# A change to a kernel

A Trainium2 kernel in raw Bass. Each change is traced through the code before it is run; then its result is given, and at the end why.

## The inputs

From the reference program:

~~~python
kernel_name = 'mk_gps_d1_gnn_r8_3be802'
~~~

The reference program's inputs, by name, type and shape:

~~~text
x: float32 [1250, 1024]
src: int32 [41250]
dst: int32 [41250]
L0_gnn_rms_w: float32 [1024]
L0_gnn_W_down: float32 [1024, 256]
L0_gnn_Wl: float32 [256, 256]
L0_gnn_Wr: float32 [256, 256]
L0_gnn_att: float32 [4, 64]
L0_gnn_W_up: float32 [256, 1024]
L0_mix_W_q: float32 [1024, 1024]
L0_mix_W_k: float32 [1024, 1024]
L0_mix_W_v: float32 [1024, 1024]
L0_ffn_gate_w: float32 [2, 1024]
L0_ffn_w1: float32 [2, 1024, 512]
L0_ffn_b1: float32 [2, 512]
L0_ffn_w2: float32 [2, 512, 1024]
L0_ffn_b2: float32 [2, 1024]
L0_ffn_sw1: float32 [1024, 512]
L0_ffn_sb1: float32 [512]
L0_ffn_sw2: float32 [512, 1024]
L0_ffn_sb2: float32 [1024]
~~~

## The kernel

This version passes the check below. Parts that the changes do not touch are left out, as marked.

~~~python
import numpy as np
import concourse.bass as bass
from concourse import mybir
from contextlib import ExitStack
f32, i32, bf16 = mybir.dt.float32, mybir.dt.int32, mybir.dt.bfloat16
ALU = mybir.AluOpType
ACT = mybir.ActivationFunctionType
AXX = mybir.AxisListType.X
N, D, HID, H, E = 1250, 1024, 256, 4, 41250
DH = HID // H
PR, T = 125, 10
NB, BR = 5, 250
KD = D // 128
G = 10
BLOCKS = E // G
EP = E // PR
QC = -(-(BLOCKS + N) // 128)
SLOTS = QC + T - 1
ROW = 125
ROWS = E // ROW
XLW, XRW = HID + H, HID + 2 * H
SUMW = HID + 2 * H + 1
RING = 4
PER_BUF = -(-G * XLW // SUMW)
BIG = 1.0e30
RNE = 12582912.0
NEG_SLOPE = 0.2
assert NB % 2 == 1 and KD // 2 == NB - 1
assert E == BLOCKS * G == PR * EP == ROWS * ROW and EP % G == 0 and QC == NB * KD + 2
class Steps:
    def __init__(self, eng, sem):
        self.eng, self.sem, self.done, self.turn = eng, sem, 0, 0
    def add(self, ins):
        ins.then_inc(self.sem, 1)
        self.done += 1
    def wait(self):
        self.eng.wait_ge(self.sem, self.turn + self.done)
    def link(self, ins):
        self.add(ins)
        self.wait()
    def enter(self, i, per):
        self.start, self.per, self.done = self.done, per, 0
        self.turn = i * per + self.start
    def leave(self, times):
        assert self.done == self.per, (self.done, self.per)
        self.done, self.turn = self.start + times * self.per, 0
def gps_layer(nc, x, src, dst, rms_w, W_down, Wl, Wr, att, W_up, W_q, W_k, W_v,
              gate_w, w1, b1, w2, b2, sw1, sb1, sw2, sb2, out):
    dram = lambda name, shape, dt=f32: nc.dram_tensor(name, shape, dt, kind="Internal").ap()
# ... lines 50 to 58 left out
    with ExitStack() as ctx:
        sb = lambda name, shape, dt=f32: ctx.enter_context(nc.sbuf_tensor(name, shape, dt))
        sem = lambda name: ctx.enter_context(nc.semaphore(name))
        WT = sb("WT", [128, 3 * KD * D])
        arena = sb("arena", [128, RING * G * XLW + G * HID])
        blk = sb("blk", [128, 6500])
        wraw = sb("wraw", [128, 2, D])
# ... lines 66 to 68 left out
        def third(a, n):
            return WT[:, 2 * KD * D + a:2 * KD * D + a + n]
# ... lines 71 to 75 left out
        shiftA, shiftB, before = (third(7632 + PR * i, PR)[0:PR] for i in range(3))
# ... lines 77 to 85 left out
        XL = arena[:, 0:RING * G * XLW].rearrange("p (r j w) -> p r j w", r=RING, j=G)
        msg = arena[:, RING * G * XLW:].rearrange("p (j f) -> p j f", j=G)
        XB = blk[:, 0:2000].rearrange("p (k r) -> p k r", k=KD)
        KVb = blk[:, 2000:4000].rearrange("p (k r) -> p k r", k=KD)
        QN = blk[:, 4000:6000 + BR]
        Qb = QN[:, 0:2000].rearrange("p (k r) -> p k r", k=KD)
        RH = arena[:, 0:QC * SUMW].rearrange("p (q w) -> p q w", q=QC)
        acc = blk[0:PR, 0:T * SUMW].rearrange("p (t w) -> p t w", t=T)
        RH_END = QC * SUMW
        def lane(a, *shape):
            n = int(np.prod(shape))
            v = arena[:, RH_END + a:RH_END + a + n]
            return v.rearrange("p (j w) -> p j w", w=shape[1]) if len(shape) == 2 else v
        ML = lane(0, QC, H)
        NL = lane(168, QC)
        PF = lane(210, QC + 1)
        FW = lane(254, QC, H)
        BW = lane(422, QC, H)
        FL = lane(590, QC, 9)
        FG = lane(968, QC, 9)
# ... lines 106 to 119 left out
        diff = sb("diff", [128, 128])
        ident = sb("ident", [128, 128])
        ones = sb("ones", [128, 128])
        onesb = sb("onesb", [PR, 128], bf16)
# ... lines 124 to 145 left out
        TAB = sb("TAB", [128, QC, 2 * G], i32)
        idx = sb("idx", [128, RING, G], i32)
        XR = sb("XR", [128, RING, XRW])
        bcol = sb("bcol", [128, 6], i32)
        tab_rows = sb("tab_rows", [128, 6, 2 * G], i32)
        ncol = sb("ncol", [128, RING], i32)
        pen = sb("pen", [128, RING, G])
        sc = sb("sc", [128, RING, G, H])
        mx = sb("mx", [128, H])
        oo = sb("oo", [128, 2, HID])
        MR = sb("MR", [128, QC, H])
        DN = sb("DN", [128, QC, H])
# ... lines 158 to 160 left out
        gwd = sb("gwd", [128, KD])
        b1s = sb("b1s", [128, 12])
        b2s = sb("b2s", [128, 3, KD])
        vb = sb("vb", [128, 2, BR])
        sq = sb("sq", [128, 2, 2 * BR])
        laneT = sq[:, :, :].rearrange("p a b -> p (a b)")[0:H, 0:774].rearrange("p (a l) -> p a l", a=6)
        part = sq[:, :, :].rearrange("p a b -> p (a b)").rearrange("p (k r) -> p k r", k=4)
        msk = vb[:, :, :]
        hot = vb[:, :, :].rearrange("p a b -> p (a b)")[:, 0:3 * PR].rearrange("p (k n) -> p k n", k=3)
        nrm = sb("nrm", [128, ROWS])
        gacc = sb("gacc", [128, KD])
        gpart = sb("gpart", [128, KD])
        flat = lambda t: t.rearrange("p a b -> p (a b)")
        src_sb = flat(oo[0:PR, :, :])[:, 0:EP].bitcast(i32)
        dst_sb = flat(vb[0:PR, :, :])[:, 0:EP].bitcast(i32)
        heads = nrm[:, 0:ROWS]
        heads_i = flat(sq[0:1, :, :])[:, 0:ROWS].bitcast(i32)
        slot_c = flat(sq[0:1, :, :])[:, ROWS:ROWS + SLOTS * (T - 1)].rearrange("p (s t) -> p s t", t=T - 1)
        hitA, hitB = (flat(XR[0:PR, :, :])[:, 420 * i:420 * i + 420].bitcast(bf16).rearrange("p (t q) -> p t q", t=T)
                      for i in range(2))
        yrow = [blk[0:PR, 5000:5000 + D].rearrange("p (k d) -> p k d", k=2),
                XR[0:PR, :, :].rearrange("p a b -> p (a b)")[:, 0:D].rearrange("p (k d) -> p k d", k=2)]
        ps = [ctx.enter_context(nc.psum_tensor(f"ps{i}", [128, 512], f32)) for i in range(8)]
        consts = sem("consts"); dv = sem("dv"); pl = sem("pl"); passed = sem("passed")
        ld_small = sem("ld_small"); ld_edges = sem("ld_edges"); ld_x = sem("ld_x"); ld_wd = sem("ld_wd")
        tab_ready = sem("tab_ready"); tab_stored = sem("tab_stored")
        heads_f = sem("heads_f"); heads_bc = sem("heads_bc"); rows_wanted = sem("rows_wanted")
        rows_here = sem("rows_here"); first_edges = sem("first_edges"); next_edges = sem("next_edges")
        unaligned = sem("unaligned"); unaligned_sums = sem("unaligned_sums"); hits = sem("hits")
        group_counts = sem("group_counts"); index_ready = sem("index_ready")
        wd_ready = sem("wd_ready"); var_ready = sem("var_ready"); std_ready = sem("std_ready")
        xn_ready = sem("xn_ready"); xT_pe = sem("xT_pe"); xT_act = sem("xT_act"); xT_dve = sem("xT_dve")
        xT_stored = sem("xT_stored"); hT_pe = sem("hT_pe"); hT_act = sem("hT_act"); lr_pe = sem("lr_pe")
        lr_act = sem("lr_act"); tabs_ready = sem("tabs_ready"); tabs_stored = sem("tabs_stored")
        w_ld = [sem("w_ld0"), sem("w_ld1")]
        wv_ld = [sem("wv_ld0"), sem("wv_ld1")]; half_pe = sem("half_pe"); half_act = sem("half_act")
        w_pe = sem("w_pe"); w_act = sem("w_act")
        tab_here = [sem(f"tab_here{k}") for k in range(6)]; edges_ready = sem("edges_ready")
        xl_here = [sem(f"xl_here{r}") for r in range(RING)]
        scores = sem("scores"); exps = sem("exps"); mul_act = sem("mul_act"); part_sums = sem("part_sums"); sums = sem("sums"); o_ready = sem("o_ready")
        o_stored = [sem("o_stored0"), sem("o_stored1")]
        xb_here = sem("xb_here"); kvq_pe = sem("kvq_pe"); sq_act = sem("sq_act")
        kv_dve = sem("kv_dve"); sq_pe = sem("sq_pe"); norm_act = sem("norm_act")
        block_dve = sem("block_dve"); q_stored = sem("q_stored")
        stats_stored = sem("stats_stored"); nodes_stored = sem("nodes_stored"); lanes_here = sem("lanes_here")
        ends_ready = sem("ends_ready"); ends_T = sem("ends_T"); carry_ready = sem("carry_ready")
        carry_back = sem("carry_back"); shift_ready = sem("shift_ready"); factor_act = sem("factor_act")
        factors_ready = sem("factors_ready"); factors_stored = sem("factors_stored")
        factors_here = sem("factors_here"); o_here = sem("o_here"); xl2_here = sem("xl2_here")
        hot_ready = sem("hot_ready"); apart = sem("apart"); rh_ready = sem("rh_ready"); slot_pe = sem("slot_pe"); acc_zero = sem("acc_zero"); slot_dve = sem("slot_dve")
        self_ready = sem("self_ready"); self_act = sem("self_act"); gnn_ready = sem("gnn_ready")
        gT_pe = sem("gT_pe"); gT_dve = sem("gT_dve")
        ff_w = sem("ff_w"); ff_small = sem("ff_small")
        xrow_here = sem("xrow_here"); q_here = sem("q_here"); slices_dve = sem("slices_dve"); x1_pe = sem("x1_pe"); x1_dve = sem("x1_dve"); mean_pe = sem("mean_pe")
        cen_dve = sem("cen_dve"); sqr_act = sem("sqr_act"); var_pe = sem("var_pe"); dev_act = sem("dev_act")
        x2_dve = sem("x2_dve"); gate_pe = sem("gate_pe"); mask_dve = sem("mask_dve"); h_pe = sem("h_pe")
        h_dve = sem("h_dve"); h_act = sem("h_act"); y_pe = sem("y_pe"); y_dve = sem("y_dve")
        yT_pe = sem("yT_pe"); yr_act = sem("yr_act"); yr_dve = sem("yr_dve"); out_stored = [sem("out_stored0"), sem("out_stored1")]
        block = ctx.enter_context(nc.Block())
        def alone(eng, s, value):
            eng.wait_ge(s, value)
            eng.sem_inc(passed)
        def chunk_of(slot, tile):
            return nc.s_assert_within(slot - tile, 0, QC - 1, skip_runtime_bounds_check_because=
                                      "tile t takes the slots from (its first chunk) + t up to (the next tile's) + t")
        @block.sync
        def _(sp):
            for s in (q_stored, *o_stored, *out_stored):
                sp.sem_inc(s)
            sp.dma_start(heads_i, dst[::ROW].rearrange("(a r) -> a r", a=1), allow_slow_non_contiguous=True).then_inc(ld_edges, 16)
            sp.dma_start(src_sb, src.rearrange("(p e) -> p e", p=PR)).then_inc(ld_edges, 16)
            sp.dma_start(dst_sb, dst.rearrange("(p e) -> p e", p=PR)).then_inc(ld_edges, 16)
            def load_w(r, W, to, done):
                sp.dma_start(to, W[bass.ds(r * 128, 128), :]).then_inc(done, 16)
            def load_rows_of_x(b):
                if b:
                    sp.wait_ge(ld_x, 16 * b)
                sp.dma_start(x_all[:, bass.ds(2 * b, 2), :], x[bass.ds(b * BR, BR), :].rearrange("(t p) d -> p t d", p=PR)).then_inc(ld_x, 16)
            for k in range(2):
# ... lines 240 to 264 left out
            def row_block(b, more_x=False, more_w=False):
                sp.wait_ge(xT_act, 2 * b + 2)
                sp.wait_ge(xT_dve, 2 * b + 2)
                sp.dma_start(xnT_d[bass.ds(b, 1)].rearrange("a p f -> (a p) f"),
                             xnTb.rearrange("p k r -> p (k r)")).then_inc(xT_stored, 16)
                if more_x:
                    load_rows_of_x(b + 3)
                if more_w:
                    for k in range(2):
                        alone(sp, half_pe, 4 * b + 2 * k + 2)
                        load_w(2 * b + 2 + k, W_q, raw[:, k, :], w_ld[k])
            def store_tables(b):
                alone(sp, tabs_ready, b + 1)
                rows = bass.ds(b * BR, BR)
                sp.dma_start(xl_tab[rows, :].rearrange("(t p) w -> p t w", p=PR), XLs[:, bass.ds(2 * b, 2), :]).then_inc(tabs_stored, 16)
                sp.dma_start(xr_tab[rows, :].rearrange("(t p) w -> p t w", p=PR), XRs[:, bass.ds(2 * b, 2), :]).then_inc(tabs_stored, 16)
# ... lines 281 to 299 left out
            def load_x(b):
                sp.dma_start(XB.rearrange("p k r -> p (k r)"),
                             xnT_d[bass.ds(b, 1)].rearrange("a p f -> (a p) f")).then_inc(xb_here, 16)
            def store_maxima(q):
                alone(sp, scores, q + 1)
                sp.dma_start(m_d[bass.ds(q * 128, 128), :],
                             MR[:, bass.ds(q, 1), :].rearrange("p a h -> p (a h)")).then_inc(stats_stored, 16)
            def store_sums(q, e):
                alone(sp, o_ready, 2 + q + 1)
                sp.dma_start(o_d[bass.ds(q, 1)].rearrange("a p f -> (a p) f"), oo[:, e % 2, :]).then_inc(o_stored[e % 2], 16)
            def edge_block(b, more):
                for e in range(KD):
                    store_sums(KD * b + e, e)
                    store_maxima(KD * b + e + 2)
                    if e == KD - 2 and more:
                        alone(sp, kvq_pe, 1 + KD * b + KD)
                        load_x(b + 1)
                alone(sp, norm_act, 1 + b + 1)
                sp.dma_start(q_d[bass.ds(b, 1)].rearrange("a p f -> (a p) f"), QN).then_inc(q_stored, 16)
            load_x(0)
            store_maxima(0)
            store_maxima(1)
            with sp.Fori(0, NB - 1) as b:
                edge_block(b, True)
            edge_block(NB - 1, False)
            sp.wait_ge(stats_stored, 16 * QC)
            sp.wait_ge(nodes_stored, 16)
            sp.dma_start(ML, m_d.rearrange("(l j) h -> l j h", j=QC)).then_inc(lanes_here, 16)
            sp.dma_start(NL, n_d.rearrange("(l j) a -> l (j a)", j=QC)).then_inc(lanes_here, 16)
            def load_sums(a, z):
                sp.dma_start(RH[:, a:z, 0:HID], o_d[a:z].rearrange("q p f -> p q f")).then_inc(o_here, 16)
            sp.wait_ge(o_stored[0], 1 + 16 * (QC // 2 - 1))
            sp.wait_ge(o_stored[1], 1 + 16 * (QC // 2 - 1))
            load_sums(2 * PER_BUF, QC - 2)
            store_sums(QC - 2, 0)
            load_sums(0, PER_BUF - 1)
            store_sums(QC - 1, 1)
            sp.wait_ge(o_stored[0], 1 + 16 * (QC // 2))
            sp.wait_ge(o_stored[1], 1 + 16 * (QC // 2))
            load_sums(PER_BUF - 1, 2 * PER_BUF)
            load_sums(QC - 2, QC)
            sp.wait_ge(q_stored, 1 + 16 * NB)
            sp.dma_start(XL2, xl_tab.rearrange("(t p) w -> p t w", p=PR)).then_inc(xl2_here, 16)
            sp.wait_ge(factors_ready, 1)
            sp.dma_start(f_d.rearrange("(l j) w -> l j w", j=QC), FL).then_inc(factors_stored, 16)
            sp.wait_ge(factors_stored, 16)
            sp.dma_start(FG, f_d.rearrange("(q p) w -> p q w", p=128)).then_inc(factors_here, 16)
            sp.dma_start(wraw[:, :, :], W_up.rearrange("(k p) d -> p k d", p=128)).then_inc(ff_w, 16)
            sp.wait_ge(kvq_pe, 1 + NB * KD)
            for e, w in enumerate((w1[0], w1[1], sw1)):
                sp.dma_start(w1s[:, e], w.rearrange("(k p) h -> p k h", p=128)).then_inc(ff_w, 16)
            for e, w in enumerate((w2[0], w2[1], sw2)):
                sp.dma_start(w2s[:, e], w.rearrange("(k p) d -> p k d", p=128)).then_inc(ff_w, 16)
            def load_rows(b):
                sp.dma_start(xrow, x[bass.ds(b * BR, BR), :].rearrange("(k p) d -> p k d", p=PR)).then_inc(xrow_here, 16)
            def load_q(b):
                sp.dma_start(qn, q_d[bass.ds(b, 1)].rearrange("a p f -> (a p) f")).then_inc(q_here, 16)
            def store_rows(b):
                for h in range(2):
                    alone(sp, yr_act, 1 + 2 * b + h + 1)
                    alone(sp, yr_dve, 1 + 2 * b + h + 1)
                    sp.dma_start(out[bass.ds(b * BR, BR), h * 512:h * 512 + 512].rearrange("(k p) d -> p k d", p=PR),
                                 yrow[h]).then_inc(out_stored[h], 16)
            sp.wait_ge(slot_dve, 3 + SLOTS)
            load_rows(0)
            load_q(0)
            def load_next(b):
                alone(sp, x1_pe, KD * b + KD)
                load_rows(b + 1)
                alone(sp, slices_dve, 3 * b + 2)
                load_q(b + 1)
            load_next(0)
            with sp.Fori(0, NB - 2) as b:
                load_next(b + 1)
                store_rows(b)
            store_rows(NB - 2)
            store_rows(NB - 1)
            for h in range(2):
                sp.wait_ge(out_stored[h], 1 + 16 * NB)
        @block.gpsimd
        def _(pool):
            g = nc.gpsimd
# ... lines 382 to 393 left out
            with pool.Fori(0, QC // 6) as i:
                at.enter(i, 2 * 6)
                for k in range(6):
                    at.add(g.tensor_copy(bcol[:, k:k + 1], bidx[:, bass.ds(6 * i + k, 1)]))
# ... lines 398 to 408 left out
            def gather(q, e):
                r = e % RING
                alone(pool, sums, q + 1)
                at.add(g.tensor_copy(idx[:, r, :], TAB[:, bass.ds(q, 1), 0:G].rearrange("p a w -> p (a w)")))
                at.add(g.tensor_copy(ncol[:, r:r + 1], nidx[:, bass.ds(q, 1)]))
                alone(pool, pl, at.turn + at.done)
                g.indirect_dma_start(XR[:, r, :], None, xr_tab[:, :],
                                     bass.IndirectOffsetOnAxis(ncol[:, r:r + 1], 0)).then_inc(xl_here[r], 16)
                for j in range(G):
                    g.indirect_dma_start(XL[:, r, j, :], None, xl_tab[:, :],
                                         bass.IndirectOffsetOnAxis(idx[:, r, j:j + 1], 0)).then_inc(xl_here[r], 16)
            with pool.Fori(0, NB) as b:
                at.enter(b, 2 * KD)
                for e in range(KD):
                    gather(KD * b + e, e)
            at.leave(NB)
            gather(NB * KD, 0)
            gather(NB * KD + 1, 1)
            pool.wait_ge(block_dve, 1 + NB)
            pool.wait_ge(q_stored, 1 + 16 * NB)
            g.memset(acc, 0.0).then_inc(acc_zero, 1)
            g.iota(iota_n, pattern=[[1, N]], base=0, channel_multiplier=0, allow_small_or_imprecise_dtypes=True).then_inc(consts, 1)
        @block.scalar
        def _(act):
            for s in (half_act, lr_act, hT_act, w_act, sq_act, norm_act, yr_act, o_ready, o_ready):
                act.sem_inc(s)
            a = nc.scalar
            def transposed_rows(w, i, done):
                for k in range(2):
                    alone(act, w_pe, done + 2 * i + k + 1)
                    for h in range(2):
                        last = a.copy(wt[:, w, 4 * h:4 * h + 4, bass.ds((2 * i + k) * 128, 128)],
                                      ps[2 * k + h][:, :].rearrange("p (k r) -> p k r", k=4))
                    last.then_inc(w_act, 1)
            def half_row(b, c):
                k, h = c // 2, c % 2
                alone(act, half_pe, 4 * b + c + 1)
                a.copy(wt[:, 1, 4 * h:4 * h + 4, bass.ds((2 * b + k) * 128, 128)],
                       ps[7][:, :].rearrange("p (k r) -> p k r", k=4)).then_inc(half_act, 1)
            def deviation(b):
                act.wait_ge(var_ready, b + 1)
                a.activation(vr[:, 1], vr[:, 0], ACT.Sqrt).then_inc(std_ready, 1)
            def copy_rows(b, first=False):
                if not first:
                    alone(act, xT_stored, 16 * b)
                    alone(act, hT_pe, b)
                for k in range(2):
                    act.wait_ge(xT_pe, 4 * b + 2 * k + 1)
                    a.copy(xnTb[:, 0:4, PR * k:PR * k + PR],
                           ps[2 * k][:, 0:4 * PR].rearrange("p (k r) -> p k r", k=4)).then_inc(xT_act, 1)
            def copy_hidden(b):
                alone(act, lr_pe, 1 + 2 * b)
                act.wait_ge(hT_pe, b + 1)
                a.copy(hTb, ps[4][:, 0:2 * BR].rearrange("p (k r) -> p k r", k=2)).then_inc(hT_act, 1)
            def scale_rows(b):
                for k in range(2):
                    alone(act, lr_pe, 1 + 2 * b + k + 1)
                    for to, cut in ((XLs, slice(0, HID)), (XRs, slice(HID, 2 * HID))):
                        last = a.mul(to[:, bass.ds(2 * b + k, 1), 0:HID].rearrange("p a d -> p (a d)"),
                                     ps[5 + k][0:PR, cut], rms[:, bass.ds(b, 1), k])
                    last.then_inc(lr_act, 1)
# ... lines 470 to 477 left out
            def row_block(b, ahead):
                half_row(b, 0)
                copy_hidden(b)
                half_row(b, 1)
                copy_rows(b + 1)
                half_row(b, 2)
                scale_rows(b)
                half_row(b, 3)
                if ahead:
                    deviation(b + 2)
# ... lines 488 to 496 left out
            def weigh(q, e):
                r = e % RING
                act.wait_ge(scores, q + 1)
                a.activation(sc[:, r], sc[:, r], ACT.Exp).then_inc(exps, 1)
                act.wait_ge(exps, q + 1)
                for j in range(G):
                    for h in range(H):
                        m = XL[:, r, j, h * DH:h * DH + DH]
                        last = a.mul(m, m, sc[:, r, j, h:h + 1])
                last.then_inc(mul_act, 1)
            def take_sum(q, e, stored):
                alone(act, o_stored[e % 2], 1 + 16 * stored)
                act.wait_ge(sums, RING + q + 1)
                a.copy(oo[:, e % 2, :], ps[5 + e % 2][:, 0:HID]).then_inc(o_ready, 1)
            weigh(0, 0)
            weigh(1, 1)
            with act.Fori(0, NB) as b:
                for e in range(KD):
                    u, k = KD * b + e, e % 2
                    take_sum(u, e, 4 * b + e // 2)
                    if e == 0:
                        alone(act, block_dve, 1 + b)
                        alone(act, q_stored, 1 + 16 * b)
                    if e >= 2:
# ... lines 521 to 548 left out
            def squares(b, odd):
                act.wait_ge(cen_dve, b + 1)
                a.activation(sqT, x2T[odd], ACT.Square).then_inc(sqr_act, 1)
            def deviations(b, first=False):
                if not first:
                    alone(act, x2_dve, b)
                act.wait_ge(var_pe, b + 1)
                a.activation(nrm[:, 0:BR], ps[2][:, 0:BR], ACT.Sqrt, bias=eps[:, :]).then_inc(dev_act, 1)
# ... lines 557 to 578 left out
        def _(dve):
            for s in (block_dve, kv_dve, slot_dve, slot_dve, slot_dve, y_dve, yr_dve):
                dve.sem_inc(s)
            v = nc.vector
            at = Steps(dve, dv)
            TT, TS, STT, RED = v.tensor_tensor, v.tensor_scalar, v.scalar_tensor_tensor, v.tensor_reduce
# ... lines 585 to 588 left out
            dve.wait_ge(consts, 5)
            TS(ident[:, :], diff[:, :], 0.0, None, ALU.is_equal)
            TS(shiftA, diff[0:PR, 0:PR], -1.0, None, ALU.is_equal)
            TS(shiftB, diff[0:PR, 0:PR], float(PR - 1), None, ALU.is_equal)
# ... lines 593 to 598 left out
            at.link(TT(cmp1, ps[7][0:PR, None, 0:ROWS].to_broadcast([PR, T, ROWS]),
                       nid[:, :, None].to_broadcast([PR, T, ROWS]), ALU.is_lt))
            at.link(RED(ix[:, 0, 0:T], cmp1, AXX, ALU.add))
            at.link(TS(ix[:, 1, 0:T], ix[:, 0, 0:T], -1.0, 0.0, ALU.add, ALU.max))
            v.tensor_copy(ridx[:, :], ix[:, 1, 0:T]).then_inc(rows_wanted, 1)
# ... lines 604 to 627 left out
            def copy_rows(b):
                for k in range(2):
                    dve.wait_ge(xT_pe, 4 * b + 2 * k + 2)
                    v.tensor_copy(xnTb[:, 4:8, PR * k:PR * k + PR],
                                  ps[2 * k + 1][:, 0:4 * PR].rearrange("p (k r) -> p k r", k=4)).then_inc(xT_dve, 1)
            heads_view = lambda ap: ap.rearrange("p t (h d) -> p t h d", h=H)
            all_t = lambda ap: ap[:, None, :].to_broadcast([PR, 2, HID])
            def tables(b):
                xl, xr = (t[:, bass.ds(2 * b, 2), :] for t in (XLs, XRs))
                alone(dve, lr_act, 1 + 2 * b + 2)
                at.link(TT(tmpX, xl[:, :, 0:HID], all_t(att2[0:PR]), ALU.mult))
                at.link(RED(lin[:, 0], heads_view(tmpX), AXX, ALU.add))
                at.link(TT(tmpX, xr[:, :, 0:HID], all_t(att2[0:PR]), ALU.mult))
                at.link(RED(lin[:, 1], heads_view(tmpX), AXX, ALU.add))
                at.link(TT(tmpX, xr[:, :, 0:HID], xl[:, :, 0:HID], ALU.add))
                at.link(STT(tmpX, tmpX, 0.0, all_t(att8[0:PR]), ALU.max, ALU.mult))
                at.link(RED(lin[:, 2], heads_view(tmpX), AXX, ALU.add))
                at.link(TT(lin[:, 3], lin[:, 0], lin[:, 1], ALU.add))
                at.add(TT(lin[:, 4], lin[:, 2], lin[:, 3], ALU.add))
# ... lines 647 to 658 left out
            v.memset(ix[:, 2, T:], float(E))
            at.link(RED(ix[:, 0, 0:T], cmp1[:, :, 0:ROW], AXX, ALU.add))
            STT(ix[:, 2, 0:T], ix[:, 1, 0:T], float(ROW), ix[:, 0, 0:T], ALU.mult, ALU.add).then_inc(first_edges, 1)
            dve.wait_ge(first_edges, 1)
            first = ix[:, 2, 0:T]
            def floor_div(to, a, d, margin, w):
                at.link(TS(ix[:, w, 0:T], a, 1.0 / d, -margin, ALU.mult, ALU.add))
                at.link(TS(to, ix[:, w, 0:T], RNE, -RNE, ALU.add, ALU.add))
# ... lines 667 to 691 left out
            at.link(TT(slot_c, cols[0:1, 0:SLOTS, None].to_broadcast([1, SLOTS, T - 1]),
                       thr[:, None, :].to_broadcast([1, SLOTS, T - 1]), ALU.is_ge))
            at.link(RED(slot_t[:, :], slot_c, AXX, ALU.add))
            v.tensor_copy(slot_i[:, :], slot_t[:, :])
            dve.wait_ge(group_counts, 1)
            at.link(TT(uns[:, 0], gid[:, :], ps[4][:, QC:2 * QC], ALU.subtract))
            at.link(TS(uns[:, 1], uns[:, 0], BLOCKS - 0.5, None, ALU.is_lt))
            TS(bidx[:, 0:QC], uns[:, 0], float(BLOCKS - 1), None, ALU.min)
            at.link(TT(ngf[:, :], uns[:, 1], ps[4][:, 0:QC], ALU.mult))
            at.link(TS(ngf[:, :], ngf[:, :], -1.0, None, ALU.add))
            TS(nidx[:, :], ngf[:, :], 0.0, None, ALU.max).then_inc(index_ready, 1)
            copy_rows(0)
            dve.wait_ge(tab_stored, 16)
            normalise_rows(1)
            def next_rows(b):
                alone(dve, xT_stored, 16 * b + 16)
                alone(dve, hT_pe, b + 1)
                copy_rows(b + 1)
            with dve.Fori(0, NB - 2) as b:
                at.enter(b, 20)
                next_rows(b)
                normalise_rows(b + 2)
                tables(b)
            at.leave(NB - 2)
            next_rows(NB - 2)
            tables(NB - 2)
            tables(NB - 1)
            def score(q, e, uses):
                r = e % RING
                s = sc[:, r]
                dve.wait_ge(xl_here[r], 16 * (G + 1) * uses)
                at.add(TT(pen[:, r, :], TAB[:, bass.ds(q, 1), G:2 * G].rearrange("p a w -> p (a w)"), ngf[:, bass.ds(q, 1)].to_broadcast([128, G]), ALU.not_equal))
                at.link(TT(msg, XL[:, r, :, 0:HID], XR[:, r, None, 0:HID].to_broadcast([128, G, HID]), ALU.add))
                at.link(STT(msg, msg, 0.0, att8[:, None, :].to_broadcast([128, G, HID]), ALU.max, ALU.mult))
                at.link(RED(s, msg.rearrange("p j (h d) -> p j h d", h=H), AXX, ALU.add))
                at.link(TT(s, s, XL[:, r, :, HID:], ALU.add))
                at.link(TT(s, s, XR[:, r, None, HID:HID + H].to_broadcast([128, G, H]), ALU.add))
                at.link(STT(s, pen[:, r, :, None].to_broadcast([128, G, H]), -BIG, s, ALU.mult, ALU.add))
                at.link(RED(mx[:, :], s.rearrange("p j h -> p h j"), AXX, ALU.max))
                at.link(TT(MR[:, bass.ds(q, 1), :].rearrange("p a h -> p (a h)"), mx[:, :], XR[:, r, HID + H:], ALU.max))
                TT(s, s, MR[:, bass.ds(q, 1), :].to_broadcast([128, G, H]), ALU.subtract).then_inc(scores, 1)
            def message(q, e):
                r = e % RING
                x = XL[:, r, :, 0:HID]
                dve.wait_ge(exps, q + 1)
                at.add(RED(DN[:, bass.ds(q, 1), :].rearrange("p a h -> p (a h)"), sc[:, r].rearrange("p j h -> p h j"),
                            AXX, ALU.add))
                dve.wait_ge(mul_act, q + 1)
                at.link(TT(x[:, 0:5], x[:, 0:5], x[:, 5:10], ALU.add))
                TT(x[:, 0:2], x[:, 0:2], x[:, 2:4], ALU.add).then_inc(part_sums, 1)
            dve.wait_ge(edges_ready, 1)
            score(0, 0, 1)
            score(1, 1, 1)
            message(0, 0)
            with dve.Fori(0, NB) as b:
                at.enter(b, KD * 11 + 3)
                for e in range(KD):
                    u = KD * b + e
                    score(u + 2, e + 2, 2 * b + (e + 2) // RING + 1)
                    message(u + 1, e + 1)
                    if e == 0:
                        alone(dve, block_dve, 1 + b)
                    dve.wait_ge(sq_act, 1 + u + 1)
                    TT(KVb[:, e, :], ps[e % 2][:, 0:BR], vb[:, e % 2, :], ALU.mult).then_inc(kv_dve, 1)
                dve.wait_ge(norm_act, 1 + b + 1)
                at.link(TS(nrm[:, 0:BR], nrm[:, 0:BR], 1e-12, None, ALU.max))
                at.link(v.reciprocal(nrm[:, 0:BR], nrm[:, 0:BR]))
                for e in range(KD):
                    last = STT(KVb[:, e, :], KVb[:, e, :], 1.0, nrm[:, 0:BR], ALU.mult, ALU.mult, accum_out=gpart[:, e:e + 1])
                at.link(last)
                TT(gacc[:, :], gacc[:, :], gpart[:, :], ALU.add).then_inc(block_dve, 1)
            at.leave(NB)
            message(NB * KD + 1, 1)
            at.link(TS(gacc[:, :], gacc[:, :], 1.0 / N, None, ALU.mult))
            dve.wait_ge(lanes_here, 32)
            v.memset(PF[:, 0:1], -BIG)
            v.memset(PF[:, QC:], -BIG)
            v.tensor_copy(ends[:, 2, :], NL[:, 0:1].to_broadcast([128, H]))
            v.tensor_copy(ends[:, 3, :], NL[:, QC - 1:QC].to_broadcast([128, H]))
            TT(edge_pen[:, 0], NL, NL[:, 0:1].to_broadcast([128, QC]), ALU.is_equal)
            TT(edge_pen[:, 1], NL, NL[:, QC - 1:QC].to_broadcast([128, QC]), ALU.is_equal)
            at.link(TT(PF[:, 1:QC], NL[:, 1:QC], NL[:, 0:QC - 1], ALU.is_equal))
            TS(edge_pen, edge_pen, BIG, -BIG, ALU.mult, ALU.add)
            at.link(TS(PF[:, 1:QC], PF[:, 1:QC], BIG, -BIG, ALU.mult, ALU.add))
            for h in range(H):
                v.tensor_tensor_scan(FW[:, :, h], PF[:, 0:QC], ML[:, :, h], -BIG, ALU.add, ALU.max)
                last = v.tensor_tensor_scan(BW[:, ::-1, h], PF[:, 1:QC + 1][:, ::-1], ML[:, ::-1, h], -BIG, ALU.add, ALU.max)
            at.link(last)
            v.tensor_copy(ends[:, 0, :], FW[:, QC - 1, :])
            v.tensor_copy(ends[:, 1, :], BW[:, 0, :]).then_inc(ends_ready, 1)
            dve.wait_ge(ends_T, 1)
            eT = ps[3][0:H, :].rearrange("p (a l) -> p a l", a=4)
            joined, single, sf, sb_ = laneT[:, 0, :], laneT[:, 1, 0:128], laneT[:, 2, :], laneT[:, 3, :]
            lastN = laneT[:, 4, 0:128]
            v.memset(joined, -BIG)
            v.memset(sf[:, 0:1], -BIG)
            v.memset(sb_[:, 128:129], -BIG)
            at.link(v.tensor_copy(lastN, eT[:, 3]))
            TT(single, lastN, eT[:, 2], ALU.is_equal)
            at.link(TT(joined[:, 1:128], lastN[:, 0:127], eT[:, 2, 1:128], ALU.is_equal))
            TS(single, single, BIG, -BIG, ALU.mult, ALU.add)
            at.link(TS(joined[:, 1:128], joined[:, 1:128], BIG, -BIG, ALU.mult, ALU.add))
            TT(laneT[:, 5, 0:128], single, joined[:, 1:129], ALU.add)
            at.link(TT(lastN, single, joined[:, 0:128], ALU.add))
            v.tensor_tensor_scan(sf[:, 1:129], lastN, eT[:, 0], -BIG, ALU.add, ALU.max)
            at.link(v.tensor_tensor_scan(sb_[:, 0:128][:, ::-1], laneT[:, 5, 0:128][:, ::-1], eT[:, 1, ::-1], -BIG, ALU.add, ALU.max))
            TT(lastN, sf[:, 0:128], joined[:, 0:128], ALU.add)
            TT(laneT[:, 5, 0:128], sb_[:, 1:129], joined[:, 1:129], ALU.add).then_inc(carry_ready, 1)
            dve.wait_ge(carry_back, 1)
            at.link(v.tensor_copy(carry.rearrange("p a h -> p (a h)"), ps[4][:, 0:3 * H]))
            wide = lambda ap: ap.to_broadcast([128, QC, H])
            at.link(TT(FW, FW, BW, ALU.max))
            for d in range(2):
                at.link(TT(BW, wide(edge_pen[:, d, :, None]), wide(carry[:, None, d, :]), ALU.add))
                at.link(TT(FW, FW, BW, ALU.max))
            TT(FL[:, :, 0:H], ML, FW, ALU.subtract).then_inc(shift_ready, 1)
            at.link(v.tensor_copy(PF[:, 0:1], carry[:, 2, 0:1]))
            at.link(TS(FL[:, :, 2 * H:], PF[:, 0:QC, None], -0.5, None, ALU.is_lt))
            TT(FL[:, :, H:2 * H], FW, wide(FL[:, :, 2 * H:]), ALU.mult)
            dve.wait_ge(factor_act, 1)
            v.memset(edge_pen[:, 0, 0:1], 0.0).then_inc(factors_ready, 1)
            dve.wait_ge(factors_here, 16)
            dve.wait_ge(o_here, 16 * 4)
            r4 = RH[:, :, 0:HID].rearrange("p q (h d) -> p q h d", h=H)
            TT(RH[:, :, HID:HID + H], DN[:, :, :], FG[:, :, 0:H], ALU.mult)
            v.tensor_copy(RH[:, :, HID + H:], FG[:, :, H:])
            def scale_sums(q, n):
                w = bass.ds(q, n)
                TT(r4[:, w], r4[:, w], FG[:, w, 0:H, None].to_broadcast([128, n, H, DH]), ALU.mult).then_inc(rh_ready, 1)
            def add_slots(i, ahead):
                if ahead:
                    scale_sums(3 * i + 6, 3)
                for k in range(3):
                    s = 3 * i + k
                    t0 = dve.value_load(slot_i[0:1, bass.ds(s, 1)], min_val=0, max_val=T - 1)
                    at_t = acc[:, bass.ds(t0, 1), :].rearrange("p a w -> p (a w)")
                    alone(dve, slot_dve, 3 + s)
                    dve.wait_ge(slot_pe, 3 + s + 1)
                    TT(at_t, at_t, ps[k][0:PR, 0:SUMW], ALU.add).then_inc(slot_dve, 1)
            scale_sums(0, 6)
            dve.wait_ge(acc_zero, 1)
            with dve.Fori(0, QC // 3 - 2) as i:
                add_slots(i, True)
            with dve.Fori(QC // 3 - 2, SLOTS // 3) as i:
                add_slots(i, False)
            dve.wait_ge(slot_dve, 3 + SLOTS)
            has = acc[:, :, SUMW - 1:SUMW]
            wide = lambda ap: ap.to_broadcast([PR, T, H])
            at.link(TS(es[:, 1, :, 0:1], has, -1.0, 1.0, ALU.mult, ALU.add))
            at.link(TT(es[:, 0], esel[:, :, :], wide(es[:, 1, :, 0:1]), ALU.mult))
            at.link(TT(es[:, 1], es[:, 0], acc[:, :, HID + H:HID + 2 * H], ALU.add))
            TT(es[:, 0], esel[:, :, :], es[:, 1], ALU.subtract).then_inc(self_ready, 1)
            dve.wait_ge(self_act, 1)
            dve.wait_ge(xl2_here, 16)
            x4 = XL2[:, :, 0:HID].rearrange("p t (h d) -> p t h d", h=H)
            a4 = acc[:, :, 0:HID].rearrange("p t (h d) -> p t h d", h=H)
            per_head = lambda ap: ap[:, :, :, None].to_broadcast([PR, T, H, DH])
            TT(es[:, 1], es[:, 0], acc[:, :, HID:HID + H], ALU.add)
            at.link(TT(x4, x4, per_head(es[:, 0]), ALU.mult))
            at.link(TS(es[:, 1], es[:, 1], 1e-16, None, ALU.add))
            at.link(v.reciprocal(es[:, 0], es[:, 1]))
# ... lines 853 to 863 left out
            def normalise_q(b, half):
                if half == 0:
                    alone(dve, q_here, 16 * (b + 1))
                    at.link(TS(q_norm, q_norm, 1e-12, None, ALU.max))
                    at.link(v.reciprocal(q_norm, q_norm))
                q = qT[:, 4 * half:4 * half + 4]
                at.link(TT(q, q, q_norm[:, None, :].to_broadcast([128, 4, BR]), ALU.mult))
            def residual(b, odd, e):
                dve.wait_ge(x1_pe, KD * b + e + 1)
                STT(x1T[odd][:, e], qT[:, e], gacc[:, e:e + 1], ps[3 + e % 2][:, 0:BR], ALU.mult, ALU.add).then_inc(x1_dve, 1)
            def add_slices(s):
                at.link(TT(part, s[:, 0:4], s[:, 4:8], ALU.add))
                at.link(TT(part[:, 0:2], part[:, 0:2], part[:, 2:4], ALU.add))
                TT(part[:, 0], part[:, 0], part[:, 1], ALU.add).then_inc(slices_dve, 1)
            def centre(b, odd):
                dve.wait_ge(x1_dve, KD * b + KD)
                add_slices(x1T[odd])
                dve.wait_ge(mean_pe, b + 1)
                TT(x2T[odd], x1T[odd], ps[5][:, None, 0:BR].to_broadcast([128, KD, BR]), ALU.subtract).then_inc(cen_dve, 1)
            def sum_squares(b):
                dve.wait_ge(sqr_act, b + 1)
                add_slices(sqT)
            def normalise(b, odd):
                dve.wait_ge(dev_act, b + 1)
                at.link(v.reciprocal(nrm[:, 0:BR], nrm[:, 0:BR]))
                TT(x2T[odd], x2T[odd], nrm[:, None, 0:BR].to_broadcast([128, KD, BR]), ALU.mult).then_inc(x2_dve, 1)
            def gate_sums(b, odd):
                dve.wait_ge(x2_dve, b + 1)
                at.link(TS(part[:, 0], x2T[odd][:, 0], gwd[:, 0:1], None, ALU.mult))
                for k in range(1, KD):
                    ins = STT(part[:, 0], x2T[odd][:, k], gwd[:, k:k + 1], part[:, 0], ALU.mult, ALU.add)
                    if k < KD - 1:
                        at.link(ins)
                ins.then_inc(slices_dve, 1)
            def masks(b, hidden):
                if hidden is not None:
                    alone(dve, h_dve, hidden)
                dve.wait_ge(gate_pe, b + 1)
                TS(msk[:, 0, :], ps[5][:, 0:BR], 0.0, None, ALU.is_le)
                TS(msk[:, 1, :], ps[5][:, 0:BR], 0.0, None, ALU.is_gt).then_inc(mask_dve, 1)
# ... lines 904 to 937 left out
            with dve.Fori(0, NB // 2) as i:
                at.enter(i, 2 * 16)
                for odd in range(2):
                    feed_forward(2 * i + odd, odd, True)
# ... lines 942 to 944 left out
        def _(pe):
            for s in (kvq_pe, lr_pe, slot_pe, slot_pe, slot_pe, *([sums] * RING)):
                pe.sem_inc(s)
            mm = nc.tensor.matmul
            def chain(out_ap, pairs, start=True, stop=True):
                for n, (l, r) in enumerate(pairs):
                    last = mm(out_ap, l, r, start=start and n == 0, stop=stop and n == len(pairs) - 1)
                return last
# ... lines 953 to 955 left out
            def transpose_row(k, src):
                for c in range(KD):
                    last = nc.tensor.transpose(ps[2 * k + c // 4][:, (c % 4) * 128:(c % 4) * 128 + 128],
                                               src[:, k, c * 128:c * 128 + 128], ident[:, :])
                last.then_inc(w_pe, 1)
            def transpose_half(b, c):
                k, h = c // 2, c % 2
                if h == 0:
                    alone(pe, w_ld[k], 16 * (KD // 2 + b + 1))
                alone(pe, half_act, 1 + 4 * b + c)
                for n in range(4):
                    last = nc.tensor.transpose(ps[7][:, n * 128:n * 128 + 128],
                                               raw[:, k, (4 * h + n) * 128:(4 * h + n) * 128 + 128], ident[:, :])
                last.then_inc(half_pe, 1)
            def transpose_rows(b, first=False):
                for k in range(2):
                    for h in range(2):
                        if h == 0:
                            pe.wait_ge(xn_ready, 2 * b + k + 1)
                            if not first:
                                alone(pe, xT_act, 2 * b)
                                alone(pe, xT_dve, 2 * b)
                        for c in range(4):
                            last = nc.tensor.transpose(ps[2 * k + h][:, c * PR:c * PR + PR],
                                                       wraw[0:PR, k, (4 * h + c) * 128:(4 * h + c) * 128 + 128], ident[0:PR, 0:PR])
                        last.then_inc(xT_pe, 1)
            def hidden(b, h):
                if h == 0:
                    alone(pe, xT_act, 2 * b + 2)
                    alone(pe, xT_dve, 2 * b + 2)
                    alone(pe, hT_act, 1 + b)
                last = chain(ps[4][:, h * BR:h * BR + BR], [(wd[:, k, h * 128:h * 128 + 128], xnTb[:, k, :]) for k in range(KD)])
                if h == 1:
                    last.then_inc(hT_pe, 1)
            def left_right(b):
                alone(pe, hT_act, 1 + b + 1)
                alone(pe, lr_act, 1 + 2 * b)
                for k in range(2):
                    hb = [hTb[:, c, k * PR:k * PR + PR] for c in range(2)]
                    chain(ps[5 + k][0:PR, 0:HID], [(hb[c], wl[:, c, :]) for c in range(2)])
                    chain(ps[5 + k][0:PR, HID:], [(hb[c], wr[:, c, :]) for c in range(2)]).then_inc(lr_pe, 1)
            with pe.Fori(0, KD // 2) as i:
                for k in range(2):
                    alone(pe, w_ld[k], 16 * (i + 1))
                    alone(pe, w_act, 1 + 2 * i)
                    transpose_row(k, raw)
            pe.wait_ge(w_act, 1 + KD)
            transpose_rows(0, first=True)
            pe.wait_ge(first_edges, 1)
            chain(ps[6][0:PR, 0:T], [(shiftA, ix[:, 2, 0:T]), (shiftB, ix[:, 2, 1:T + 1])]).then_inc(next_edges, 1)
            pe.wait_ge(unaligned, 1)
            mm(ps[5][0:PR, 0:T], before, ix[:, 7, 0:T], start=True, stop=True)
            mm(ps[5][0:PR, 16:16 + T], ones[0:PR, 0:PR], ix[:, 7, 0:T], start=True, stop=True).then_inc(unaligned_sums, 1)
            pe.wait_ge(hits, 1)
            chain(ps[4][:, 0:2 * QC], [p for t in range(T) for p in
                  ((stepR[:, t, :], hitA[:, t, :]), (onesb[:, :], hitB[:, t, :]))]).then_inc(group_counts, 1)
            pe.wait_ge(wd_ready, 1)
            pe.wait_ge(index_ready, 1)
            with pe.Fori(0, NB - 1) as b:
                hidden(b, 0)
                transpose_half(b, 0)
                hidden(b, 1)
                transpose_half(b, 1)
                transpose_rows(b + 1)
                transpose_half(b, 2)
                left_right(b)
                transpose_half(b, 3)
            hidden(NB - 1, 0)
            hidden(NB - 1, 1)
            left_right(NB - 1)
            with pe.Fori(0, KD // 2) as i:
                for k in range(2):
                    alone(pe, wv_ld[k], 16 * (i + 1))
                    alone(pe, w_act, 1 + KD + 2 * i + k - 1)
                    transpose_row(k, wraw)
            pe.wait_ge(w_act, 1 + 2 * KD)
            pe.wait_ge(half_act, 1 + 2 * KD)
            def sum_messages(q, e):
                alone(pe, o_ready, 2 + q - 1)
                alone(pe, part_sums, q + 1)
                chain(ps[5 + e % 2][:, 0:HID], [(ident[:, :], XL[:, e % RING, j, 0:HID]) for j in (0, 1, 4)]).then_inc(sums, 1)
            with pe.Fori(0, NB) as b:
                alone(pe, xb_here, 16 * (b + 1))
                for e in range(KD):
                    k = e % 2
                    freed = KD * b + (0 if e < 2 else e - 1)
                    alone(pe, sq_act, 1 + freed)
                    alone(pe, kv_dve, 1 + freed)
                    for w, to in ((0, ps[k][:, 0:BR]), (1, ps[k][:, BR:2 * BR]), (2, ps[2 + k][:, 0:BR])):
                        last = chain(to, [(wt[:, w, c, e * 128:e * 128 + 128], XB[:, c, :]) for c in range(KD)])
                        if w == 0:
                            sum_messages(KD * b + e, e)
                    last.then_inc(kvq_pe, 1)
                    for s in ([e - 1] if e else []) + ([e] if e == KD - 1 else []):
                        alone(pe, sq_act, 1 + KD * b + s + 1)
                        if s == 0:
                            alone(pe, norm_act, 1 + b)
                        last = mm(ps[4][:, 0:2 * BR], ones[:, :], sq[:, s % 2, :], start=s == 0, stop=s == KD - 1)
                        last.then_inc(sq_pe, 1)
            sum_messages(NB * KD, 0)
            sum_messages(NB * KD + 1, 1)
            pe.wait_ge(norm_act, 1 + NB)
            pe.wait_ge(ends_ready, 1)
            for i in range(4):
                last = nc.tensor.transpose(ps[3][0:H, i * 128:i * 128 + 128], ends[:, i, :], ident[:, :])
            last.then_inc(ends_T, 1)
            pe.wait_ge(carry_ready, 1)
            for i, a in enumerate((4, 5, 0)):
                last = nc.tensor.transpose(ps[4][:, i * H:i * H + H], laneT[:, a, 0:128], ident[0:H, 0:H])
            last.then_inc(carry_back, 1)
            def slots(i, scaled):
                alone(pe, rh_ready, scaled)
                for k in range(3):
                    s = 3 * i + k
                    t0 = pe.value_load(slot_i[0:1, bass.ds(s, 1)], min_val=0, max_val=T - 1)
                    alone(pe, slot_dve, 3 + s - 2)
                    alone(pe, hot_ready, s + 1)
                    mm(ps[k][0:PR, 0:SUMW], hot[:, k, :], RH[:, bass.ds(chunk_of(s, t0), 1), :].rearrange("p a w -> p (a w)"), start=True, stop=True).then_inc(slot_pe, 1)
            with pe.Fori(0, QC // 3 - 2) as i:
                slots(i, i + 1)
            with pe.Fori(QC // 3 - 2, SLOTS // 3) as i:
                slots(i, QC // 3 - 1)
            for b in range(NB):
# ... lines 1079 to 1081 left out
                for h in range(2):
                    for k in range(2):
                        last = nc.tensor.transpose(ps[3 + b % 2][:, h * BR + k * PR:h * BR + k * PR + PR],
                                                   acc[:, 2 * b + k, h * 128:h * 128 + 128], ident[0:PR, 0:PR])
                last.then_inc(gT_pe, 1)
            pe.wait_ge(gT_dve, NB)
            pe.wait_ge(ff_w, 16 * 7)
            def residual(b, e, first=False):
                if e >= 2 or not first:
                    alone(pe, x1_dve, KD * b + e - 1)
                to = ps[3 + e % 2]
                cut = slice(e * 128, e * 128 + 128)
                mm(to[:, 0:PR], xrow[:, 0, cut], ident[0:PR, 0:PR], start=True, stop=False)
                mm(to[:, PR:BR], xrow[:, 1, cut], ident[0:PR, 0:PR], start=False, stop=False)
                chain(to[:, 0:BR], [(wraw[:, k, cut], gT[:, k, bass.ds(b * BR, BR)]) for k in range(2)], start=False).then_inc(x1_pe, 1)
            def over_lanes(step, to, weights, done):
                alone(pe, slices_dve, step)
                mm(to[:, 0:BR], weights[:, :], part[:, 0], start=True, stop=True).then_inc(done, 1)
# ... lines 1100 to 1102 left out
            def feed_forward(b, odd, more):
                alone(pe, x2_dve, b + 1)
                alone(pe, y_dve, 1 + KD * b)
                for j in range(12):
# ... lines 1107 to 1109 left out
                    elif j >= 10:
                        alone(pe, h_act, 12 * b + j - 1)
                    chain(ps[j % 2][:, 0:BR], [(w1s[:, x, k, c:c + 128], x2T[odd][:, k]) for k in range(KD)]).then_inc(h_pe, 1)
                    if more and j < KD:
                        if j == 0:
# ... lines 1115 to 1118 left out
                for e in range(KD):
# ... lines 1120 to 1124 left out
                    if e == 0:
                        chain(ps[0][:, 0:BR], steps[:11], stop=False)
                        alone(pe, h_act, 12 * b + 12)
                        chain(ps[0][:, 0:BR], steps[11:], start=False).then_inc(y_pe, 1)
                    else:
                        chain(ps[e % 2][:, 0:BR], steps).then_inc(y_pe, 1)
                    if more and e == 0:
                        variance(b + 1)
                    if more and e == 3:
                        gate(b + 1)
                for h in range(2):
                    alone(pe, y_dve, 1 + KD * b + 4 * h + 4)
                    for k, copied in enumerate((yr_act, yr_dve)):
                        alone(pe, copied, 1 + 2 * b + h)
                        for c in range(4):
                            last = nc.tensor.transpose(ps[6 + k][0:PR, c * 128:c * 128 + 128],
                                                       x1T[odd][:, 4 * h + c, k * PR:k * PR + PR], ident[:, :])
                        last.then_inc(yT_pe, 1)
            pe.wait_ge(xrow_here, 16)
# ... lines 1144 to 1152 left out
_INS = ["x", "src", "dst", "L0_gnn_rms_w", "L0_gnn_W_down", "L0_gnn_Wl", "L0_gnn_Wr", "L0_gnn_att", "L0_gnn_W_up",
        "L0_mix_W_q", "L0_mix_W_k", "L0_mix_W_v", "L0_ffn_gate_w", "L0_ffn_w1", "L0_ffn_b1", "L0_ffn_w2",
        "L0_ffn_b2", "L0_ffn_sw1", "L0_ffn_sb1", "L0_ffn_sw2", "L0_ffn_sb2"]
def kernel(**inputs):
# ... lines 1157 to 1162 left out
    for name in _INS:
        a = _np.ascontiguousarray(inputs[name])
        arrays[f"in_{name}_dram"] = a
        args.append(nc.dram_tensor(f"in_{name}_dram", a.shape, _mybir.dt.from_np(a.dtype), kind="ExternalInput").ap())
    args.append(nc.dram_tensor("out_0_dram", (1250, 1024), _mybir.dt.float32, kind="ExternalOutput").ap())
# ... lines 1168 to 1171 left out
~~~

## The check

Each version is built for the chip and then run in the instruction-level simulator with its race detector on. The run must end, and the outputs must be finite and agree with the reference within bounds. A version can fail by a data race, a semaphore race, a deadlock, NaN or inf, wrong values, a read of memory that it has not written, or a refusal by the build. The simulator fills memory that was never written with NaN and refuses most reads of bytes that still belong to an earlier tile.

## Change 1, to the kernel above

~~~diff
--- before.py
+++ after.py
@@ -197,7 +197,7 @@
         w_pe = sem("w_pe"); w_act = sem("w_act")
         tab_here = [sem(f"tab_here{k}") for k in range(6)]; edges_ready = sem("edges_ready")
         xl_here = [sem(f"xl_here{r}") for r in range(RING)]
-        scores = sem("scores"); exps = sem("exps"); mul_act = sem("mul_act"); part_sums = sem("part_sums"); sums = sem("sums"); o_ready = sem("o_ready")
+        scores = sem("scores"); exps = sem("exps"); mul_act = sem("mul_act"); denominators = sem("denominators"); sums = sem("sums"); o_ready = sem("o_ready")
         o_stored = [sem("o_stored0"), sem("o_stored1")]
         xb_here = sem("xb_here"); kvq_pe = sem("kvq_pe"); sq_act = sem("sq_act")
         kv_dve = sem("kv_dve"); sq_pe = sem("sq_pe"); norm_act = sem("norm_act")
@@ -732,19 +732,15 @@
                 TT(s, s, MR[:, bass.ds(q, 1), :].to_broadcast([128, G, H]), ALU.subtract).then_inc(scores, 1)
             def message(q, e):
                 r = e % RING
-                x = XL[:, r, :, 0:HID]
                 dve.wait_ge(exps, q + 1)
-                at.add(RED(DN[:, bass.ds(q, 1), :].rearrange("p a h -> p (a h)"), sc[:, r].rearrange("p j h -> p h j"),
-                            AXX, ALU.add))
-                dve.wait_ge(mul_act, q + 1)
-                at.link(TT(x[:, 0:5], x[:, 0:5], x[:, 5:10], ALU.add))
-                TT(x[:, 0:2], x[:, 0:2], x[:, 2:4], ALU.add).then_inc(part_sums, 1)
+                RED(DN[:, bass.ds(q, 1), :].rearrange("p a h -> p (a h)"), sc[:, r].rearrange("p j h -> p h j"),
+                    AXX, ALU.add).then_inc(denominators, 1)
             dve.wait_ge(edges_ready, 1)
             score(0, 0, 1)
             score(1, 1, 1)
             message(0, 0)
             with dve.Fori(0, NB) as b:
-                at.enter(b, KD * 11 + 3)
+                at.enter(b, KD * 9 + 3)
                 for e in range(KD):
                     u = KD * b + e
                     score(u + 2, e + 2, 2 * b + (e + 2) // RING + 1)
@@ -762,6 +758,7 @@
                 TT(gacc[:, :], gacc[:, :], gpart[:, :], ALU.add).then_inc(block_dve, 1)
             at.leave(NB)
             message(NB * KD + 1, 1)
+            dve.wait_ge(block_dve, 1 + NB)
             at.link(TS(gacc[:, :], gacc[:, :], 1.0 / N, None, ALU.mult))
             dve.wait_ge(lanes_here, 32)
             v.memset(PF[:, 0:1], -BIG)
@@ -810,6 +807,7 @@
             TT(FL[:, :, H:2 * H], FW, wide(FL[:, :, 2 * H:]), ALU.mult)
             dve.wait_ge(factor_act, 1)
             v.memset(edge_pen[:, 0, 0:1], 0.0).then_inc(factors_ready, 1)
+            dve.wait_ge(denominators, QC)
             dve.wait_ge(factors_here, 16)
             dve.wait_ge(o_here, 16 * 4)
             r4 = RH[:, :, 0:HID].rearrange("p q (h d) -> p q h d", h=H)
@@ -1032,8 +1030,8 @@
             pe.wait_ge(half_act, 1 + 2 * KD)
             def sum_messages(q, e):
                 alone(pe, o_ready, 2 + q - 1)
-                alone(pe, part_sums, q + 1)
-                chain(ps[5 + e % 2][:, 0:HID], [(ident[:, :], XL[:, e % RING, j, 0:HID]) for j in (0, 1, 4)]).then_inc(sums, 1)
+                alone(pe, mul_act, q + 1)
+                chain(ps[5 + e % 2][:, 0:HID], [(ident[:, :], XL[:, e % RING, j, 0:HID]) for j in range(G)]).then_inc(sums, 1)
             with pe.Fori(0, NB) as b:
                 alone(pe, xb_here, 16 * (b + 1))
                 for e in range(KD):
~~~

### Trace

1. Hunks in order.
 - Semaphore list: `part_sums` goes, `denominators` comes; the number of semaphores stays the same.
 - `message`: loses the wait on `mul_act` and both in-place adds on `XL[:, r]`. Its reduction into `DN` now increments `denominators` instead of `dv`.
 - `at.enter`: `KD * 11 + 3` becomes `KD * 9 + 3`.
 - After the last `message`: new `dve.wait_ge(block_dve, 1 + NB)` before `gacc` is scaled.
 - Before the read of `DN`: new `dve.wait_ge(denominators, QC)`.
 - `sum_messages` on the tensor engine: waits on `mul_act` instead of `part_sums`, and chains `range(G)`, ten matmuls, into bank 5 or 6.

2. Names. `part_sums` was incremented in `message` and waited on in `sum_messages`; both printed uses are gone. `denominators` is made in the semaphore list, incremented in `message` and waited on once. The local `x` in `message` was used only by the removed adds, so dropping it leaves no dangling name.

3. Does the step count still satisfy `assert self.done == self.per`? In `score`: the `pen` add is 1, then links for the msg add, the STT, the RED, `s + XL`, `s + XR`, the penalty STT, RED into `mx`, and TT into `MR`: 9 in all. The last TT increments `scores`. `message` now adds 0. The tail of a block has TS, reciprocal and `at.link(last)`: 3. With KD = 8 that is 75, equal to `KD * 9 + 3`. The two scores before the loop give start = 18, and after `at.leave(NB)` the base is 18 + 5·75, which matches the increments made. The count agrees.

4. Total of `denominators`: `message(0)`, then u+1 for u = 0..39 gives 1..40, then `message(NB * KD + 1, 1)` is 41. That is 42 = QC. Only the Vector queue increments it, so `wait_ge(denominators, QC)` can be met only when all 42 have completed. `TT(RH[:, :, HID:HID + H], DN...)` follows that wait, so every column of `DN` is written before it is read.

5. Arithmetic. Formerly slices 5..9 were added to 0..4, then 2,3 to 0,1, and the tensor engine summed slices 0, 1 and 4: all ten slices. Now ten identity matmuls sum j = 0..9 directly. `weigh` multiplies every j and h of `XL[:, r, j, ...]` by `sc`, so all ten are weighted. `chain` sets start at n = 0 and stop at n = 9. The output is 256 fp32 columns, 1 KiB of a 2 KiB bank. Operands are the 128×128 `ident` and 128×256 fp32 slices, the same kinds as before. The sum is the same up to fp32 order.

6. Does the tensor engine read `XL` only after its last writer? The writers are the gather and the ACT in-place multiplies. `last.then_inc(mul_act, 1)` sits on the last of 40 multiplies. The Trainium skill's PSUM page says the ScalarE queue is strict FIFO and that an increment attached to an engine instruction fires on completion, so `mul_act >= q + 1` covers all of `weigh(q)`. For q = 0 it waits for 1, for q = 20 for 21, for q = 41 for 42; ACT increments once per q. The Vector engine no longer writes `XL`, so no second writer is missed.

7. Ring reuse of `XL` and `XR`. `gather(q)` waits for `sums >= q + 1`, with 4 increments up front, hence the sum of q−4. gather(4) needs 5, the sum of q = 0. That sum followed `mul_act` 1, which followed `scores` 1, the last instruction of `score(0)`; all Vector reads of `XL[:, 0]` and `XR[:, 0]` precede it. For gather(41) the value is 42, the sum of q = 37, slot 1. The overwrite is ordered without the Vector engine's old wait.

8. Ring reuse of `sc`: two readers of `sc[:, r]` remain, the ACT multiplies and the `DN` reduction. `score(q + 4)` overwrites it. It first waits on `xl_here[r]`, whose gather waited for the sum of q, hence `mul_act` of q: the ACT reads are done. The `DN` reduction of q now has no `dv` count; is its read finished before the write? It is issued three scores earlier (`message(u + 1)` follows `score(u + 2)`; the overwrite is `score(u + 5)`). The Trainium skill's PSUM page gives the VectorE queue as strict FIFO, and `dv` waits of the scores in between complete instructions issued after the reduction. So the read is over. Its input side waits for `exps >= q + 1`, so it sees the exponentials and not the raw scores.

9. Banks 5 and 6. `sum_messages(0)` starts after `o_ready >= 1`, met by the two increments up front, so does anything else protect the last `scale_rows` read of `ps[5]`? `mul_act` does: ACT runs `scale_rows(NB - 1)` before `weigh(0)`, so the increment covers it; `ps[6]` is covered the same way at q = 1. Later, q needs `o_ready >= q + 1`, meaning `take_sum(q - 2)` has read the bank. The Vector reads of `ps[5]` and `ps[6]` in the index section precede `index_ready`, which the tensor engine waited on.

10. Did `part_sums` carry any other order from Vector to tensor? Tensor writes to `ps[k]` wait on `kv_dve` and `sq_act`; `ps[4]` waits on `norm_act`; the later `ps[3]` transposes wait on `ends_ready`, a Vector increment. None leans on the removed wait.

11. The `gacc` write. `TT(gacc...).then_inc(block_dve, 1)` was formerly followed by a linked add in `message` that ordered it before `TS(gacc...)`. That link is gone; `block_dve` starts at 1 and gets one increment per block, so 1 + NB = 6 means the fifth block's add has completed. The read after write is held by the new wait.

12. Arena reuse at the end. SUMW = 265, so RH spans columns 0..11130, XL 0..10400 and msg 10400..12960. `load_sums(20, 40)` touches 5300..10600, ring slots 2 and 3 (last used by q = 38, 39) and some of msg. SP waits for both `o_stored` at 1 + 16·20, so sums 38 and 39 were read out, and `stats_stored` at 16·42 puts every score behind it. `load_sums(0, 9)` ends at 2385, inside slot 0, after `o_ready` for q = 40. The rest follow q = 41. With the Vector engine's in-place adds out of `XL`, fewer accesses need covering. The lanes at 11130 up lie in msg, also after all scores. The omitted view lines do not touch what changed, as far as the printed code shows.

13. Cycle of waits? Tensor sum(u) needs `weigh(u)`; that needs `score(u)`; that needs gather(u), which needs sum(u−4). ACT runs `weigh(0)` and `weigh(1)` ahead; the later `weigh` calls are in omitted lines and unchanged. Vector waits only became fewer: `message` needs `exps`, which ACT signals before its multiplies. The new waits are on the queue's own earlier increments. No cycle closes.

14. Weighing: no fault found. The riskiest new access is the ten-slice tensor read of `XL`, closed by `alone(pe, mul_act, q + 1)`; next is the reduction outside `dv`, closed by the `dv` waits of the scores in between and `dve.wait_ge(denominators, QC)`. The forecast is that it passes.

Verdict before the run: it passes the check (chance of passing: 90 in 100).

### Result

The version failed with a data race.

~~~text
RaceCondition: Single-core race (core 0)
WRITE(blk) without proper synchronization with prior op WRITE(blk) which is DVE instruction #755, but this WRITE is only synchronized with DVE instructions through #748. The current op is SDMA packets on HWDGE queue of SP (qSPDynamicHW) engines 0,1,2,3,4 (#162 on engine 0).
Prior Instruction I-3530 : DVE TensorScalarPtr out=[dt.float32@blk_set+2500:[[6500, 128], [1, 250]], dt.float32@gpart_set+2:[[8, 128], [1, 1]]] in=[dt.float32@blk_set+2500:[[6500, 128], [1, 250]], 1, dt.float32@nrm_set:[[330, 128], [1, 250]]] op0=AluOpType.mult reverse0=False op1=AluOpType.mult reverse1=False apply_transpose=False is_tensor_scalar_addr=False is_scalar_tensor_tensor=True is_tensor_tensor_scan=False negate_second_output=False 
Current Instruction I-514 :  SP DMACopy wait:S[q_stored]>=81 out=[dt.float32@blk_set+2650:[[6500, 125], [260, 10], [1, 260]]] in=[dt.float32@xl_tab_set:[[260, 125], [32500, 10], [1, 260]]] queue=qSPDynamicHW mode=Copy oob_is_err=True cce_op=AluOpType.bypass single_packet=False ant_dge_precooked=True  update:S[xl2_here]+=16
~~~

## Trying a fix

The message sets SP's load of `XL2` (I-514, `blk` from column 2650, waiting for `q_stored` >= 81) against the Vector `STT` into `KVb` column 2500. That is 2000 + 2·250, so e = 2 of the last block; its columns end at 2750 and overlap `XL2`. Counting back from #755: `STT` e = 0 is #753, reciprocal #752, `TS` #751, last `kv_dve` `TT` #750, `denominators` `RED` #749. So #748 is the `TT` of `score(41)` that raises `scores`. Formerly `message(41)`, after the block's tail, raised `part_sums`, and sum 41, `o_ready` and `o_stored` carried that order to SP. The replacement `alone(pe, mul_act, q + 1)` reaches back only to `scores`. Step 11 restored the lost order for `gacc` alone. SP needs the fifth `block_dve` increment immediately before this load; delaying the tensor sums is unnecessary.

~~~diff
--- before.py
+++ after.py
@@ -340,4 +340,5 @@
             load_sums(QC - 2, QC)
             sp.wait_ge(q_stored, 1 + 16 * NB)
+            sp.wait_ge(block_dve, 1 + NB)
             sp.dma_start(XL2, xl_tab.rearrange("(t p) w -> p t w", p=PR)).then_inc(xl2_here, 16)
             sp.wait_ge(factors_ready, 1)
~~~

`block_dve` starts at 1 and gains one per block. Its value 6 follows `at.link(last)`, so all eight `STT` accesses to `KVb` precede the load. The last increment needs nothing that SP issues after the wait, so no cycle closes, and no later increment exists to miscount. Pool's clearing of `acc` already waits for the same count. Other printed reuses keep Vector waits; the remaining risk is a left-out Scalar line that leaned on `part_sums` through `sums`. Chance of passing: 88 in 100.

The patched version passed the check.

The run confirms that ordering SP's `XL2` load after the last block's Vector tail removes the race; the patched version was not run on a chip. The patch cures the fault and keeps the whole change, with `XL` still summed over ten slices by the tensor engine. The kernel before change 1 already held that load behind the tail of the last block, and what SP issues after the load waits for `factors_ready`, which Vector raises later still. The printed code shows no other place to mend.

## Why change 1 failed

The Trainium skill's page "Trainium Architecture — The Big Picture" says that the engines run in parallel and synchronize only through semaphores. So the `XL2` load needs a chain of waits that starts after the last Vector access to those bytes. `norm_act` cannot start it: Vector runs these STTs only after `norm_act`. Nothing printed orders the pair on a chip either, so late STTs could read or overwrite `XL2` data; whether timing exposes it is not run.

The trace in hindsight. Step 10 asked only whether `part_sums` carried order "from Vector to tensor" and ended "None leans on the removed wait". The order ran on to SP. Step 12 followed SP's loads into the arena, said "fewer accesses need covering", and stopped before the next DMA, into `XL2`; no step visited `blk`. Its last sentence set the omitted view lines aside, although the printed load takes its destination from a view that is not printed.

`sp.wait_ge(q_stored, 1 + 16 * NB)` directly before that load points to `QN`, inside `blk`. `XL2` is 2600 columns wide, and only 2500 of the 6500 lie past `KVb`'s end at 4000, so a placement touching `QN` must overlap `KVb`. The printed Pool code also waits for `block_dve` beside `q_stored` before its memset of `acc`.

Step 11 noticed that the removed link had ordered the end of the block for Vector itself, and did not ask who else relied on it. Step 14's pass falls with step 10. Step 3's "start = 18" counts only the two scores before the loop: the same `Steps` object also carries the links made earlier, such as those on `cmp1` and in `tables`, so the start and the base after `at.leave(NB)` are larger. The 75 per block stands, and that slip has no part in the failure.

To carry over. When a semaphore hop from one engine is removed, follow its old signal through every later engine to each instruction or DMA that reuses a buffer. Check that for each conflicting pair some remaining chain still starts after the earlier access, whether that access is a read or a write.
